# A change to a kernel

A Trainium2 kernel in raw Bass. Each change is traced through the code before it is run; then its result is given, and at the end why.

## The inputs

From the reference program:

~~~python
kernel_name = 'mk_seq_preln_d1_jaxref_r2_c3e78d'
~~~

The reference program's inputs, by name, type and shape:

~~~text
L0_attn_x: float32 [2, 8192, 512]
L0_attn_Wq: float32 [512, 512]
L0_attn_bq: float32 [512]
L0_attn_Wk: float32 [512, 512]
L0_attn_bk: float32 [512]
L0_attn_Wv: float32 [512, 512]
L0_attn_bv: float32 [512]
L0_attn_Wg1: float32 [512, 16]
L0_attn_bg1: float32 [16]
L0_attn_Wg2: float32 [16, 512]
L0_attn_bg2: float32 [512]
L0_ffn_router_w: float32 [64, 512]
L0_ffn_w_gate: float32 [64, 512, 384]
L0_ffn_w_up: float32 [64, 512, 384]
L0_ffn_w_down: float32 [64, 384, 512]
L0_ffn_ws_gate_up: float32 [512, 768]
L0_ffn_ws_down: float32 [384, 512]
~~~

## The kernel

This version passes the check below. Parts that the changes do not touch are left out, as marked.

~~~python
import math
from contextlib import ExitStack
import concourse.bass as bass
from concourse import mybir
ACT = mybir.ActivationFunctionType
ALU = mybir.AluOpType
AX = mybir.AxisListType
f32, f32r, bf16, i32 = mybir.dt.float32, mybir.dt.float32r, mybir.dt.bfloat16, mybir.dt.int32
P = 128
DIM = 512
KC = DIM // P
H, D = 16, 32
C = 64
HC = C // 2
# ... lines 15 to 17 left out
NTOK = BATCH * LEN
TB = 256
NT = TB // P
NCH = TB // C
NBLK = NTOK // TB
E, TOPK, CAP = 64, 8, 256
F = 384
# ... lines 25 to 29 left out
SCALE = 1.0 / math.sqrt(D)
# ... lines 31 to 33 left out
WPART = KC * F
# ... lines 35 to 44 left out
        self.sem, self.n, self.early = sem, n, early
    def after(self, block, k):
        return self.early + self.n * block + k + 1
class Turn:
    def __init__(self, pair, odd):
        self.pair, self.odd = pair, odd
    def value(self, event, k=None, back=0):
        k = event.n - 1 if k is None else k
        return self.pair * (2 * event.n) + event.after(self.odd - back, k)
    def next(self, n=1):
        return Turn(self.pair, self.odd + n)
    @property
    def buf(self):
        return self.odd % 2
# ... lines 59 to 70 left out
def apart(engine, done):
    engine.sem_inc(done, 1)
def phase_tokens(nc, x_rows, Wq, bq, Wk, bk, Wv, bv, Wg1, bg1, Wg2, bg2, router_w, ws_gate_up,
                 ws_down, out_rows, norm_rows, table_dram):
    ctx = ExitStack()
    with ctx:
        def sb(name, shape, dt=f32):
            return ctx.enter_context(nc.sbuf_tensor(name, shape, dt))
        def sem(name):
            return ctx.enter_context(nc.semaphore(name))
        ident = sb("ident", [P, P])
        causal = sb("causal", [P, C])
        decay_mask = sb("decay_mask", [P, P])
        seg_start = sb("seg_start", [P, TB])
        before = sb("before", [P, P], bf16)
# ... lines 86 to 88 left out
        keep = sb("keep", [P, NBLK + 1])
        wq, wk, wv = ([sb(f"{n}{i}", [P, KC, DIM], f32r) for i in "hl"] for n in ("wq", "wk", "wv"))
        wsgu = [sb(f"wsgu{i}", [P, KC, 2 * F], f32r) for i in "hl"]
        wsd = [sb(f"wsd{i}", [P, FC, DIM], f32r) for i in "hl"]
        wg1 = [sb(f"wg1{i}", [P, KC, GP], f32r) for i in "hl"]
# ... lines 94 to 99 stand in the diff
        b1h = sb("b1h", [GP, 1])
        b2 = sb("b2", [P, KC])
        b2h = sb("b2h", [P, KC])
        nowhere = sb("nowhere", [P, SLOTS // P], i32)
        X = [sb(f"X{i}", [P, NT, DIM]) for i in range(2)]
# ... lines 105 to 109 left out
        XN = sb("XN", [P, NT, DIM])
        XT = [sb(f"XT{i}", [P, KC, TB], f32r) for i in "hl"]
# ... lines 112 to 114 left out
        AL = sb("AL", [P, KC, TB])
        EX = sb("EX", [P, KC, TB])
        QT = [sb(f"QT{i}", [P, KC, TB]) for i in range(2)]
        KT = [sb(f"KT{i}", [P, KC, TB]) for i in range(2)]
        QD = sb("QD", [P, KC, TB])
# ... lines 120 to 134 stand in the diff
        X2 = sb("X2", [P, NT, DIM])
        st2 = sb("st2", [P, NT, 6])
# ... lines 137 to 143 left out
        PB = sb("PB", [P, NT, E])
# ... lines 145 to 147 left out
        RP = sb("RP", [P, NT, E])
# ... lines 149 to 158 left out
        toki = sb("toki", [P, NT], i32)
        TG = sb("TG", [P, TB])
# ... lines 161 to 169 stand in the diff
        consts_done = sem("consts_done")
        gate_clear = sem("gate_clear")
        weights_in = sem("weights_in")
        table_clear = sem("table_clear")
        rw_turned = sem("rw_turned")
        rw_ready = sem("rw_ready")
# ... lines 176 to 188 stand in the diff
        slots_used = event("slots_used")
        var1_ready = event("var1_ready")
# ... lines 191 to 195 left out
        xl_ready = event("xl_ready", 2)
# ... lines 197 to 202 left out
        q_filled = event("q_filled", 2)
        q_ready = event("q_ready", 4)
        k_filled = event("k_filled", 2)
        k_ready = event("k_ready", 4)
# ... lines 207 to 210 left out
        qd_ready = event("qd_ready")
        kd_ready = event("kd_ready")
        v_filled = event("v_filled", 2)
        v_ready = event("v_ready", 2)
        ktok_filled = event("ktok_filled", 2)
        ktok_ready = event("ktok_ready", 2)
# ... lines 217 to 229 stand in the diff
        w_ready = event("w_ready", 4)
        ot_filled = event("ot_filled", 4)
        ot_evac = event("ot_evac", 4)
        at_filled = event("at_filled", 2)
        x2_ready = event("x2_ready", 2)
        var2_ready = event("var2_ready", 2)
# ... lines 236 to 238 left out
        x2h_ready = event("x2h_ready", 2)
        x2l_ready = event("x2l_ready", 2)
# ... lines 241 to 258 left out
        READ = {"DK": (dk_used, 0), "G1": (g1_tanh, 1),
                "Qa": (q_ready, 1), "Qb": (q_ready, 3), "G2a": (th_ready, 1), "G2b": (th_ready, 3),
                "Ka": (k_ready, 1), "Kb": (k_ready, 3), "ATr0": (x2_ready, 0), "ATr1": (x2_ready, 1),
                "V0": (v_ready, 0), "V1": (v_ready, 1), "KTok0": (ktok_ready, 0), "KTok1": (ktok_ready, 1),
# ... lines 263 to 275 stand in the diff
            rows = src.rearrange("(c p) n -> p c n", p=P)
            for i, (high, low) in enumerate(zip(pieces_of(w[0], chunks, width), pieces_of(w[1], chunks, width))):
                st = stages[len(staged)]
                st = (st[:, :, :].rearrange("p a b -> p (a b)")[:, 0:chunks * TB].rearrange("p (c n) -> p c n", c=chunks))
                staged.append((st, high, low, rows[:, :, i * TB:(i + 1) * TB]))
        wg1_f = XR[:, 1, 0:KC * GP].rearrange("p (c n) -> p c n", c=KC)
        rw = XR[0:E, 0, 0:DIM]
        staged.append((wg1_f, wg1[0][:, :, :], wg1[1][:, :, :], None))
        WEIGHT_DMAS = 8
        piece_in = [sem(f"piece_in{i}") for i in range(len(staged) - 1)]
        def heads(half, r=None):
            return [(4 * g + q, g, q) for g in (2 * half, 2 * half + 1) for q in range(4) if r in (None, q)]
        block = ctx.enter_context(nc.Block())
        @block.sync
        def _(sp):
            def load_x(t):
                sp.dma_start(X[t.buf][:, :, :], x_rows[t.pair * 2 + t.odd, :, :, :]).then_inc(x_loaded.sem, 16)
            sp.wait_ge(begun, 1)
            load_x(Turn(0, 0))
            for (dst, _, _, src), come in zip(staged[:-1], piece_in):
                sp.dma_start(dst, src).then_inc(come, 16)
            sp.wait_ge(gate_clear, 1)
            sp.dma_start(wg1_f[:, :, 0:GH], Wg1.rearrange("(c p) n -> p c n", p=P)).then_inc(weights_in, 16)
            sp.dma_start(wg2[0:GH, :], Wg2).then_inc(weights_in, 16)
            sp.dma_start(rw, router_w).then_inc(weights_in, 16)
            for dst, src in ((bq4, bq), (bk4, bk), (b2, bg2)):
                sp.dma_start(dst[:, :], src.rearrange("(c p) -> p c", p=P)).then_inc(weights_in, 16)
# ... lines 303 to 315 stand in the diff
                sp.wait_ge(x2_ready.sem, t.value(x2_ready))
                if last:
# ... lines 318 to 324 stand in the diff
                sp.dma_start(out_rows[t.pair * 2 + t.odd, :, :, :], X2[:, :, :]).then_inc(out_stored.sem, 16)
            with sp.Fori(0, NBLK // 2 - 1) as pair:
                for odd in range(2):
                    turn(Turn(pair, odd), False)
            end = NBLK // 2 - 1
# ... lines 330 to 336 stand in the diff
        def _(pool):
            links = [0]
            def link(ins):
                links[0] += 1
                ins.then_inc(pool_chain, 1)
                pool.wait_ge(pool_chain, links[0])
# ... lines 343 to 352 left out
            link(nc.gpsimd.memset(causal[:, :], 0.0))
            for h in range(2):
# ... lines 355 to 361 stand in the diff
                                             fill=0.0, base=0, pattern=[[0, 2], [1, C]], channel_multiplier=-1))
            link(nc.gpsimd.memset(before[:, :], 1.0))
# ... lines 364 to 383 left out
            def bc(ap, n):
                return ap.unsqueeze(2).to_broadcast([ap.shape[0], ap.shape[1], n])
            def decayed_q(t):
                pool.wait_ge(q_ready.sem, t.value(q_ready))
                pool.wait_ge(inverted.sem, t.value(inverted))
                pool.wait_ge(ot_filled.sem, t.value(ot_filled, back=1))
                apart(pool, pool_apart)
                nc.gpsimd.tensor_tensor(QD[:, :, :], QT[t.buf][:, :, :], EX[:, :, :], ALU.mult).then_inc(qd_half.sem, 1)
                pool.wait_ge(qd_half.sem, t.value(qd_half))
                apart(pool, pool_apart)
                first = QD[:, :, :].rearrange("p c (n s) -> p (c n) s", s=C)[:, :, 0:HC]
                r = AL[:, :, :].rearrange("p c (n s) -> p (c n) s", s=C)[:, :, HC - 1]
                nc.gpsimd.tensor_tensor(first, first, bc(r, HC), ALU.mult).then_inc(qd_ready.sem, 1)
# ... lines 397 to 403 stand in the diff
                pool.wait_ge(kd_half.sem, t.value(kd_half))
                apart(pool, pool_apart)
                first = KD[:, :, :].rearrange("p c (n s) -> p (c n) s", s=C)[:, :, 0:HC]
                m = FS[t.buf][:, :, :, 0].rearrange("p c n -> p (c n)")
                nc.gpsimd.tensor_tensor(first, first, bc(m, HC), ALU.mult).then_inc(kd_ready.sem, 1)
# ... lines 409 to 434 left out
        def _(act):
            def normalise(t):
                act.wait_ge(shift1_ready.sem, t.value(shift1_ready))
                act.wait_ge(xt_filled.sem, t.value(xt_filled, back=1))
                for k in range(NT):
                    ins = nc.scalar.activation(XN[:, k, :], X[t.buf][:, k, :], ACT.Identity, bias=sh1[:, k:k + 1],
                                               scale=rs1[:, k:k + 1])
                ins.then_inc(xn_ready.sem, 1)
            def xt_evac(t):
# ... lines 444 to 450 stand in the diff
                act.wait_ge(s1_ready.sem, t.value(s1_ready, back=1))
                nc.scalar.activation(t1[:, :], bank_of("G1")[0:GP, 0:TB], ACT.Tanh, bias=b1h[:, :], scale=0.5).then_inc(g1_tanh.sem, 1)
                nc.scalar.activation(z1[:, :], bank_of("G1")[0:GP, 0:TB], ACT.Identity, bias=b1[:, :], scale=1.0).then_inc(g1_tanh.sem, 1)
            def gate2(t, k):
                act.wait_ge(g2_filled.sem, t.value(g2_filled, k))
                if k == 0:
                    act.wait_ge(kd_ready.sem, t.value(kd_ready, back=1))
                for m in (2 * k, 2 * k + 1):
                    nc.scalar.activation(AL[:, m, :], bank_of("G2a" if k == 0 else "G2b")[:, (m % 2) * TB:(m % 2 + 1) * TB],
                                         ACT.Tanh, bias=b2h[:, m:m + 1], scale=0.25).then_inc(th_ready.sem, 1)
# ... lines 461 to 478 stand in the diff
                    act.wait_ge(at_filled.sem, t.value(at_filled, back=1))
                nc.scalar.activation(OTs[u // 2][:, 2 * (u % 2):2 * (u % 2) + 2, :],
                                     ot_bank[:, 0:2 * P].rearrange("p (a b) -> p a b", a=2),
                                     ACT.Copy).then_inc(ot_evac.sem, 1)
            def x2t(t):
                act.wait_ge(v_filled.sem, t.next().value(v_filled))
                for k in range(2):
                    act.wait_ge(x2t_filled.sem, t.value(x2t_filled, k))
                    nc.scalar.activation(XT[0][:, 2 * k:2 * k + 2, :], bank_of("X2Ta" if k == 0 else "X2Tb")[:, :]
                                         .rearrange("p (a b) -> p a b", a=2), ACT.Copy).then_inc(x2h_ready.sem, 1)
            def hidden_high(t, m):
# ... lines 490 to 492 left out
                nc.scalar.activation(HT[0][:, m, :], WG[:, :], ACT.Copy).then_inc(hh_ready.sem, 1)
# ... lines 494 to 497 left out
            def router_exp(t):
                act.wait_ge(logits_shifted.sem, t.value(logits_shifted))
                nc.scalar.activation(PB[:, :, :], LG[:, :, :], ACT.Exp).then_inc(router_exped.sem, 1)
            def gu(t, m):
# ... lines 502 to 506 left out
                nc.scalar.activation(TG[:, :], bank_of(f"GU{m}")[:, 0:TB], ACT.Tanh, scale=0.5).then_inc(gu_tanh.sem, 1)
            for i, (piece, high, _, _) in enumerate(staged):
# ... lines 509 to 512 left out
                    act.wait_ge(rw_turned, 1)
                nc.scalar.activation(high, piece, ACT.Copy).then_inc(w_high, 1)
# ... lines 515 to 525 stand in the diff
            xt_evac(t)
            gate1(t)
# ... lines 528 to 573 left out
        def _(pe):
            seen = []
            def take(job, t, jobs):
                at = jobs.index(job)
# ... lines 578 to 644 left out
            def state_updates(t, odd, jobs=JOBS):
                o = t if jobs is PROJECT else t.next()
                pe.wait_ge(ktok_ready.sem, o.value(ktok_ready))
                pe.wait_ge(v_ready.sem, o.value(v_ready))
# ... lines 649 to 654 left out
                rows = slice(C * odd, C * odd + C)
                for c in range(odd, NCH, 2):
                    for h in range(H):
                        g, r = divmod(h, 4)
                        col = (c * KC + g) * D
                        last = nc.tensor.matmul(b[D * r:D * r + D, col:col + D],
# ... lines 661 to 706 stand in the diff
                if u == 0:
                    pe.wait_ge(xl_ready.sem, t.next().value(xl_ready, 1))
                for hp in range(4):
                    last = nc.tensor.transpose(pt_bank[:, hp * P:(hp + 1) * P],
                                               PR[u % 2][:, 2 * hp:2 * hp + 2, :].rearrange("p a b -> p (a b)"), ident[:, :])
                last.then_inc(pt_filled.sem, 1)
# ... lines 713 to 748 stand in the diff
                for g in range(KC):
                    last = nc.tensor.transpose(b[:, g * P:(g + 1) * P], OTs[tile][:, g, :], ident[:, :])
# ... lines 751 to 802 left out
            pe.wait_ge(consts_done, 1)
            pe.wait_ge(weights_in, 16 * WEIGHT_DMAS)
# ... lines 805 to 811 stand in the diff
                xt(first, k)
            gate1(first, PROJECT)
            project(first, 0, wq, q_filled, ("Qa", "Qb"), PROJECT)
            for k in range(2):
                gate2(first, k, PROJECT)
            project(first, 1, wq, q_filled, ("Qa", "Qb"), PROJECT)
# ... lines 818 to 823 left out
            pe.wait_ge(v_ready.sem, first.value(v_ready))
            pe.wait_ge(ktok_ready.sem, first.value(ktok_ready))
            for odd in range(2):
                state_updates(first, odd, PROJECT)
            for k in range(2):
                xt(first.next(), k)
# ... lines 830 to 858 stand in the diff
                    values(t, 0, chunks=(2, 3))
# ... lines 860 to 882 left out
                    down(t, 1, (1, 2))
# ... lines 884 to 890 stand in the diff
                links[0] += 1
                t = links[1]
                dve.wait_ge(dve_chain, links[0] if t is None else t.pair * (2 * LINKS) + (START + t.odd * LINKS + links[0]))
            v = nc.vector
            def bc(ap, n):
                return ap.unsqueeze(2).to_broadcast([ap.shape[0], ap.shape[1], n])
            def mid(ap, n):
                return ap.unsqueeze(1).to_broadcast([ap.shape[0], n, ap.shape[1]])
            def segs(ap):
                return ap.rearrange("p c (s t) -> p (c s) t", t=HC)
            def norm1(t):
                dve.wait_ge(x_loaded.sem, t.value(x_loaded))
                for k in range(NT):
                    ins = v.bn_stats(st1[:, k, :], X[t.buf][:, k, :])
                link(ins)
                apart(dve, dve_apart)
                for k in range(NT):
                    ins = v.bn_aggr(mv1[:, k, :], st1[:, k, :])
# ... lines 909 to 918 left out
            def decays(t):
                dve.wait_ge(al_ready.sem, t.value(al_ready))
                dve.wait_ge(qd_ready.sem, t.value(qd_ready, back=1))
                v.memset(segs(EX[:, :, :])[:, :, 0:1], 0.0)
                link(v.tensor_copy(segs(EX[:, :, :])[:, :, 1:HC], segs(AL[:, :, :])[:, :, 0:HC - 1]))
                for m in range(KC):
                    ins = v.tensor_tensor_scan(EX[:, m, :], EX[:, m, :], seg_start[:, :], 0.0, ALU.mult, ALU.add)
                link(ins)
                link(v.tensor_tensor(AL[:, :, :], EX[:, :, :], AL[:, :, :], ALU.mult))
            def products(t):
                v.tensor_copy(FS[t.buf][:, :, :, :].rearrange("p c n a -> p (c n a)"),
                              segs(AL[:, :, :])[:, :, HC - 1]).then_inc(fs_ready.sem, 1)
                dve.wait_ge(fs_ready.sem, t.value(fs_ready))
            def inverse(t, m):
                ins = v.reciprocal(AL[:, m, :], AL[:, m, :])
                if m == KC - 1:
                    ins.then_inc(inverted.sem, 1)
                else:
                    link(ins)
            def values(t, k):
                dve.wait_ge(v_filled.sem, t.value(v_filled, k))
# ... lines 940 to 946 stand in the diff
                dve.wait_ge(ot_filled.sem, t.value(ot_filled, back=1))
                for c in chunks:
                    mid_f, end_f = FS[t.buf][:, :, c, 0], FS[t.buf][:, :, c, 1]
                    if c == 0:
                        ins = v.scalar_tensor_tensor(R[:, c, :, :], S[:, :, :], keep[:, bass.ds(t.pair * 2 + t.odd, 1)],
                                                     bc(mid_f, D), ALU.mult, ALU.mult)
                    else:
                        ins = v.tensor_tensor(R[:, c, :, :], S[:, :, :], bc(mid_f, D), ALU.mult)
                    ins.then_inc(r_ready.sem, 1)
                    dve.wait_ge(r_ready.sem, t.value(r_ready, c))
                    dk = bank_of("DK")[:, c * P:(c + 1) * P].rearrange("p (g e) -> p g e", g=KC)
                    ins = v.tensor_tensor(U[:, :, :], R[:, c, :, :], dk, ALU.add)
                    if c == NCH - 1:
                        ins.then_inc(dk_used.sem, 1)
                        dve.wait_ge(dk_used.sem, t.value(dk_used))
                    else:
# ... lines 963 to 987 stand in the diff
                if u >= 2:
                    dve.wait_ge(ot_filled.sem, t.value(ot_filled, u - 2))
                else:
                    dve.wait_ge(ot_filled.sem, t.value(ot_filled, back=1))
                v.tensor_tensor(WT[u % 2][:, :, :], pt_bank[:, :].rearrange("p (n k) -> p n k", k=P), AM[u % 2][:, :, :],
                                ALU.add).then_inc(w_ready.sem, 1)
            def residual(t, k):
# ... lines 995 to 997 left out
                v.tensor_tensor(X2[:, k, :], bank_of(f"ATr{k}")[:, :], X[t.buf][:, k, :], ALU.add).then_inc(x2_ready.sem, 1)
# ... lines 999 to 1015 left out
            def route_b(t):
# ... lines 1017 to 1021 left out
                for k in range(NT):
                    ins = v.max(top[:, k, :], PB[:, k, :])
                link(ins)
                apart(dve, dve_apart)
                for k in range(NT):
                    ins = v.match_replace(RP[:, k, :], top[:, k, :], PB[:, k, :], -1.0)
# ... lines 1028 to 1035 left out
            def route_c(t):
# ... lines 1037 to 1047 left out
                for k in range(NT):
                    ins = v.max(key8[:, k, :], T1[:, k, :])
# ... lines 1050 to 1052 left out
                v.tensor_scalar(slot8[:, :, :], key8[:, :, :], -1.0, float(NOWHERE), ALU.mult, ALU.add).then_inc(slots_ready.sem, 1)
                dve.wait_ge(slots_ready.sem, t.value(slots_ready))
                link(v.tensor_scalar(tokf[:, :], tokf[:, :], float(TB), None, ALU.add))
# ... lines 1056 to 1069 stand in the diff
                b = bank_of(f"GU{m}")
                link(v.scalar_tensor_tensor(WG[:, :], TG[:, :], 1.0, b[:, 0:TB], ALU.add, ALU.mult))
                v.scalar_tensor_tensor(WG[:, :], WG[:, :], 0.5, b[:, TB:2 * TB], ALU.mult, ALU.mult).then_inc(gu_ready.sem, 1)
            def hidden_low(t, m):
# ... lines 1074 to 1076 left out
                    dve.wait_ge(dn_filled.sem, t.value(dn_filled, back=1))
                v.tensor_tensor(HT[1][:, m, :], WG[:, :], HT[0][:, m, :].bitcast(f32), ALU.subtract).then_inc(hl_ready.sem, 1)
# ... lines 1079 to 1085 stand in the diff
            dve.wait_ge(consts_made, 1)
            for i, (piece, high, low, _) in enumerate(staged):
# ... lines 1088 to 1090 left out
                v.tensor_tensor(low, piece, high.bitcast(f32), ALU.subtract).then_inc(w_low, 1)
            dve.wait_ge(weights_in, 16 * WEIGHT_DMAS)
            dve.wait_ge(rw_ready, 1)
            v.tensor_tensor(rwT[1][:, :, :], bank[0][:, 0:KC * E].rearrange("p (a b) -> p a b", a=KC),
                            rwT[0][:, :, :].bitcast(f32), ALU.subtract).then_inc(w_low, 1)
# ... lines 1096 to 1111 left out
            with dve.Fori(0, NBLK // 2) as pair:
                for odd in range(2):
                    t = Turn(pair, odd)
                    n = t.next()
# ... lines 1116 to 1133 stand in the diff
                    softmax_b(t, 3)
                    norm2(t, 0)
                    weights(t, 3)
                    inverse(n, 1)
# ... lines 1138 to 1159 left out
def phase_experts(nc, w_gate, w_up, w_down, out_flat, norm_dram, table_dram):
    ctx = ExitStack()
    with ctx:
        def sb(name, shape, dt=f32):
            return ctx.enter_context(nc.sbuf_tensor(name, shape, dt))
        def sem(name):
            return ctx.enter_context(nc.semaphore(name))
# ... lines 1167 to 1183 left out
        bank = [ctx.enter_context(nc.psum_tensor(f"ebank{i}", [P, 512], f32)) for i in range(7)]
        TURN, HID, DOWN = (0, 1), (2, 3, 4), (5, 6)
        primed = []
        def event(name, n=1):
            primed.append(Event(sem(name), n, n))
            return primed[-1]
        ident_made = sem("ident_made")
        table_in = sem("table_in")
        pool_apart = sem("pool_apart2")
# ... lines 1193 to 1203 left out
        xl_ready = event("xl_ready", 2)
# ... lines 1205 to 1215 left out
        def _(sp):
# ... lines 1217 to 1235 left out
        def _(pool):
# ... lines 1237 to 1289 left out
        def _(act):
# ... lines 1291 to 1323 left out
        def _(pe):
# ... lines 1325 to 1333 left out
            with pe.Fori(0, E // 2) as pair:
                for odd in range(2):
# ... lines 1336 to 1338 left out
                    for m in range(FC):
                        pe.wait_ge(hf_ready.sem, t.value(hf_ready, m, back=1))
                        for a in range(2):
                            for c in range(KC):
                                at = a * WPART + c * F + m * P
# ... lines 1344 to 1350 left out
                    for m, k in ((0, 0), (1, 0), (0, 1), (1, 1), (2, 0), (2, 1)):
# ... lines 1352 to 1355 left out
                        at = 2 * WPART + m * DIM
# ... lines 1357 to 1363 left out
        def _(dve):
# ... lines 1365 to 1380 left out
            def xl(t):
                for k in range(ST):
                    dve.wait_ge(xh_ready.sem, t.value(xh_ready, k))
                    part = slice(k * P, (k + 1) * P)
# ... lines 1385 to 1439 left out
~~~

## The check

Each version is built for the chip and then run in the instruction-level simulator with its race detector on. The run must end, and the outputs must be finite and agree with the reference within bounds. A version can fail by a data race, a semaphore race, a deadlock, NaN or inf, wrong values, a read of memory that it has not written, or a refusal by the build. The simulator fills memory that was never written with NaN and refuses most reads of bytes that still belong to an earlier tile.

## Change 1, to the kernel above

~~~diff
--- before.py
+++ after.py
@@ -94,6 +94,7 @@
         wg2 = sb("wg2", [GP, DIM])
         rwT = [sb(f"rwT{i}", [P, KC, E], f32r) for i in "hl"]
         bq4 = sb("bq4", [P, KC])
+        bq4s = sb("bq4s", [P, KC])
         bk4 = sb("bk4", [P, KC])
         bvb = sb("bvb", [P, DIM])
         b1 = sb("b1", [GP, 1])
@@ -120,15 +121,14 @@
         KD = sb("KD", [P, KC, TB])
         FS = [sb(f"FS{i}", [P, KC, NCH, 2]) for i in range(2)]
         V = sb("V", [P, NT, DIM])
-        V2 = sb("V2", [P, NT, DIM])
         KTok = sb("KTok", [P, NT, DIM])
         S = sb("S", [P, KC, D])
         U = sb("U", [P, KC, D])
         R = sb("R", [P, NCH, KC, D])
-        MX = sb("MX", [P, 8])
+        MX = [sb(f"MX{i}", [P, 8]) for i in range(2)]
         PR = [sb(f"PR{i}", [P, 8, C]) for i in range(2)]
-        SU = sb("SU", [P, 8])
-        RU = sb("RU", [P, 8])
+        SU = [sb(f"SU{i}", [P, 8]) for i in range(2)]
+        RU = [sb(f"RU{i}", [P, 8]) for i in range(2)]
         AM = [sb(f"AM{i}", [P, 4, P]) for i in range(2)]
         WT = [sb(f"WT{i}", [P, 4, P]) for i in range(2)]
         OTs = [sb(f"OTs{i}", [P, KC, P]) for i in range(2)]
@@ -161,9 +161,8 @@
         WG = sb("WG", [P, TB])
         HT = [sb(f"HT{i}", [P, FC, TB], f32r) for i in "hl"]
         bank = [ctx.enter_context(nc.psum_tensor(f"bank{i}", [P, 512], f32)) for i in range(GB)]
-        s_bank = ctx.enter_context(nc.psum_tensor("s_bank", [P, 512], f32))
+        sa = ctx.enter_context(nc.psum_tensor("sa", [P, 2, 512], f32))
         pt_bank = ctx.enter_context(nc.psum_tensor("pt_bank", [P, 512], f32))
-        a_bank = ctx.enter_context(nc.psum_tensor("a_bank", [P, 512], f32))
         ot_bank = ctx.enter_context(nc.psum_tensor("ot_bank", [P, 512], f32))
         begun = sem("begun")
         consts_made = sem("consts_made")
@@ -176,13 +175,12 @@
         w_high = sem("w_high")
         w_low = sem("w_low")
         pool_chain = sem("pool_chain")
-        pe_apart, dve_apart, pool_apart, sp_apart = (sem(f"{e}_apart") for e in ("pe", "dve", "pool", "sp"))
+        pe_apart, dve_apart, pool_apart = (sem(f"{e}_apart") for e in ("pe", "dve", "pool"))
         primed = []
         def event(name, n=1):
             primed.append(Event(sem(name), n, n))
             return primed[-1]
         x_loaded = event("x_loaded", 16)
-        v_swapped = event("v_swapped", 32)
         rows_stored = event("rows_stored", 16)
         out_stored = event("out_stored", 16)
         scattered = Event(sem("scattered"), 16 * TOPK * NT, 0)
@@ -217,13 +215,10 @@
         dk_filled = event("dk_filled", 2)
         r_ready = event("r_ready", 4)
         dk_used = event("dk_used")
-        s_rows = event("s_rows", 12)
-        a_rows = event("a_rows", 12)
-        s_filled = event("s_filled", 4)
-        s_masked = event("s_masked", 4)
-        a_filled = event("a_filled", 4)
+        a_first = event("a_first", 4)
+        scored = event("scored", 4)
         a_masked = event("a_masked", 4)
-        shifted = event("shifted", 4)
+        max_ready = event("max_ready", 4)
         exped = event("exped", 4)
         p_ready = event("p_ready", 4)
         pt_filled = event("pt_filled", 4)
@@ -263,13 +258,14 @@
                 "X2Ta": (x2l_ready, 0), "X2Tb": (x2l_ready, 1), "RL": (lt_ready, 0),
                 "RLT": (logits_shifted, 0), "GU0": (gu_ready, 0),
                 "GU1": (gu_ready, 1), "GU2": (gu_ready, 2), "DN0": (out_ready, 0), "DN1": (out_ready, 1)}
-        XT_BANK = (s_bank, pt_bank)
+        XT_BANK = (sa[:, 0, :], pt_bank[:, :])
+        S_COLS, A_COLS = slice(0, 4 * C), slice(4 * C, 8 * C)
         POS_COLS = slice(2 * P, 2 * P + 3 * E)
         def bank_of(job):
             return bank[BANK_OF[job]]
         def pieces_of(w, chunks, width):
             return [w[:, 0:chunks, i:i + TB] for i in range(0, width, TB)]
-        stages = [QT[0], QT[1], KT[0], KT[1], QD, KD, V, V2, KTok, AL, EX]
+        stages = [QT[0], QT[1], KT[0], KT[1], QD, KD, V, X2, KTok, AL, EX]
         staged = []
         for w, src, chunks, width in ((wq, Wq, KC, DIM), (wk, Wk, KC, DIM), (wv, Wv, KC, DIM),
                                       (wsgu, ws_gate_up, KC, 2 * F), (wsd, ws_down, FC, DIM)):
@@ -303,13 +299,6 @@
             sp.dma_start(b1[0:GH, :], bg1.rearrange("(p o) -> p o", o=1)).then_inc(weights_in, 16)
             sp.dma_start(bvb[:, :], bv.rearrange("(o n) -> o n", o=1).to_broadcast([P, DIM])).then_inc(weights_in, 16)
             load_x(Turn(0, 1))
-            def swap_v(t):
-                sp.wait_ge(ot_filled.sem, t.value(ot_filled, back=1))
-                apart(sp, sp_apart)
-                sp.wait_ge(v_ready.sem, t.value(v_ready))
-                for a, b in ((0, C), (C, 0)):
-                    sp.dma_start(V2[a:a + C, :, :], V[b:b + C, :, :]).then_inc(v_swapped.sem, 16)
-            swap_v(Turn(0, 0))
             sp.wait_ge(consts_made, 1)
             sp.dma_start(table_dram.rearrange("(p c) o -> p (c o)", p=P), nowhere[:, :]).then_inc(table_clear, 16)
             def turn(t, last):
@@ -318,7 +307,6 @@
                     sp.dma_start(X[t.buf][:, :, :], x_rows[0, :, :, :]).then_inc(x_loaded.sem, 16)
                 else:
                     load_x(Turn(t.pair, t.odd + 2))
-                swap_v(t.next())
                 sp.wait_ge(rows_ready.sem, t.value(rows_ready))
                 sp.dma_start(norm_rows[t.pair * 2 + t.odd, :, :, :], XR[:, :, :]).then_inc(rows_stored.sem, 16)
                 sp.wait_ge(out_ready.sem, t.value(out_ready))
@@ -330,7 +318,6 @@
             for odd in range(2):
                 turn(Turn(end, odd), True)
             sp.wait_ge(x_loaded.sem, 16 * (NBLK + 3))
-            sp.wait_ge(v_swapped.sem, 32 * (NBLK + 2))
             sp.wait_ge(rows_stored.sem, 16 * (NBLK + 1))
             sp.wait_ge(out_stored.sem, 16 * (NBLK + 1))
         @block.gpsimd
@@ -355,7 +342,7 @@
                 link(nc.gpsimd.affine_select(out=causal[h * C:(h + 1) * C, :], in_=causal[h * C:(h + 1) * C, :],
                                              compare_op=ALU.is_ge, fill=NEG, base=0, pattern=[[-1, C]],
                                              channel_multiplier=1))
-            link(nc.gpsimd.memset(decay_mask[:, :], 1.0))
+            link(nc.gpsimd.memset(decay_mask[:, :], math.sqrt(D)))
             for h in range(2):
                 link(nc.gpsimd.affine_select(out=decay_mask[h * C:(h + 1) * C, :],
                                              in_=decay_mask[h * C:(h + 1) * C, :], compare_op=ALU.is_gt,
@@ -397,7 +384,7 @@
             def decayed_k(t):
                 pool.wait_ge(k_ready.sem, t.value(k_ready))
                 pool.wait_ge(inverted.sem, t.value(inverted))
-                pool.wait_ge(a_filled.sem, t.value(a_filled, back=1))
+                pool.wait_ge(scored.sem, t.value(scored, back=1))
                 pool.wait_ge(ktok_filled.sem, t.value(ktok_filled, back=1))
                 apart(pool, pool_apart)
                 nc.gpsimd.tensor_tensor(KD[:, :, :], KT[t.buf][:, :, :], AL[:, :, :], ALU.mult).then_inc(kd_half.sem, 1)
@@ -444,7 +431,7 @@
                 act.wait_ge(gu_filled.sem, t.value(gu_filled, back=2))
                 for k in range(2):
                     act.wait_ge(xt_filled.sem, t.value(xt_filled, k))
-                    nc.scalar.activation(XT[0][:, 2 * k:2 * k + 2, :], XT_BANK[k][:, :].rearrange("p (a b) -> p a b", a=2),
+                    nc.scalar.activation(XT[0][:, 2 * k:2 * k + 2, :], XT_BANK[k].rearrange("p (a b) -> p a b", a=2),
                                          ACT.Copy).then_inc(xh_ready.sem, 1)
             def gate1(t):
                 act.wait_ge(g1_filled.sem, t.value(g1_filled))
@@ -461,18 +448,23 @@
             def alpha(t):
                 act.wait_ge(th_ready.sem, t.value(th_ready))
                 nc.scalar.activation(AL[:, :, :], AL[:, :, :], ACT.Copy, bias=0.55, scale=0.45).then_inc(al_ready.sem, 1)
-            def qk_evac(t, k, filled, ready, dst, bias, names):
+            def qk_evac(t, k, filled, ready, dst, bias, scale, names):
                 act.wait_ge(filled.sem, t.value(filled, k))
                 for m in (2 * k, 2 * k + 1):
                     nc.scalar.activation(dst[t.buf][:, m, :], bank_of(names[k])[:, (m % 2) * TB:(m % 2 + 1) * TB],
-                                         ACT.Identity, bias=bias[:, m:m + 1], scale=1.0).then_inc(ready.sem, 1)
+                                         ACT.Identity, bias=bias[:, m:m + 1], scale=scale).then_inc(ready.sem, 1)
             def ktok_evac(t, k):
                 act.wait_ge(ktok_filled.sem, t.value(ktok_filled, k))
                 act.wait_ge(dk_filled.sem, t.value(dk_filled, back=1))
-                nc.scalar.activation(KTok[:, k, :], bank_of(f"KTok{k}")[:, :], ACT.Copy).then_inc(ktok_ready.sem, 1)
+                nc.scalar.activation(KTok[:, k, :], bank_of(f"KTok{k}")[:, :], ACT.Copy,
+                                     scale=math.sqrt(D)).then_inc(ktok_ready.sem, 1)
             def exp(t, u):
-                act.wait_ge(shifted.sem, t.value(shifted, u))
-                nc.scalar.activation(PR[u % 2][:, :, :], PR[u % 2][:, :, :], ACT.Exp, scale=SCALE).then_inc(exped.sem, 1)
+                b = u % 2
+                act.wait_ge(max_ready.sem, t.value(max_ready, u))
+                for j in range(8):
+                    ins = nc.scalar.activation(PR[b][:, j, :], PR[b][:, j, :], ACT.Exp, bias=MX[b][:, j:j + 1], scale=1.0,
+                                               accum_out=SU[b][:, j:j + 1])
+                ins.then_inc(exped.sem, 1)
             def ot(t, u):
                 act.wait_ge(ot_filled.sem, t.value(ot_filled, u))
                 if u % 2 == 0:
@@ -515,11 +507,12 @@
             nc.scalar.activation(rwT[0][:, :, :], bank[0][:, 0:KC * E].rearrange("p (a b) -> p a b", a=KC), ACT.Copy).then_inc(rw_ready, 1)
             nc.scalar.mul(b1h[:, :], b1[:, :], 0.5).then_inc(rw_ready, 1)
             nc.scalar.mul(b2h[:, :], b2[:, :], 0.5).then_inc(rw_ready, 1)
-            act.wait_ge(rw_ready, 3)
+            nc.scalar.mul(bq4s[:, :], bq4[:, :], SCALE).then_inc(rw_ready, 1)
+            act.wait_ge(rw_ready, 4)
             def q_evac(t, k):
-                qk_evac(t, k, q_filled, q_ready, QT, bq4, ("Qa", "Qb"))
+                qk_evac(t, k, q_filled, q_ready, QT, bq4s, SCALE, ("Qa", "Qb"))
             def k_evac(t, k):
-                qk_evac(t, k, k_filled, k_ready, KT, bk4, ("Ka", "Kb"))
+                qk_evac(t, k, k_filled, k_ready, KT, bk4, 1.0, ("Ka", "Kb"))
             act.wait_ge(w_low, len(staged) + 1)
             t = Turn(0, 0)
             normalise(t)
@@ -661,46 +654,43 @@
                                                 KTok[rows, c // 2, h * D:(h + 1) * D],
                                                 V[rows, c // 2, h * D:(h + 1) * D], start=True, stop=True)
                 last.then_inc(dk_filled.sem, 1)
-            def scores(t, u, groups=range(4)):
+            def scores(t, u):
                 tile, half = divmod(u, 2)
-                if u == 0 and 0 in groups:
-                    pe.wait_ge(qd_ready.sem, t.value(qd_ready))
-                    pe.wait_ge(kd_ready.sem, t.value(kd_ready))
-                if 0 in groups:
-                    pe.wait_ge(s_masked.sem, t.value(s_masked, u - 1))
-                    pe.wait_ge(a_masked.sem, t.value(a_masked, u - 1))
-                    if u == 0:
-                        pe.wait_ge(xl_ready.sem, t.next().value(xl_ready, 0))
                 q, k, qd, kd = QT[t.buf], KT[t.buf], QD, KD
-                for r in groups:
-                    rows = slice(D * r, D * r + D)
-                    if r:
-                        pe.wait_ge(s_rows.sem, t.value(s_rows, 3 * u + r - 1))
-                    apart(pe, pe_apart)
-                    for h, g, _ in heads(half, r):
-                        n = h - 8 * half
-                        for cc in range(2):
-                            at = (2 * tile + cc) * C
-                            last_s = nc.tensor.matmul(s_bank[C * cc:C * cc + C, n * C:n * C + C], q[rows, g, at:at + C],
-                                                      k[rows, g, at:at + C], start=True, stop=True)
-                    if r == 3:
-                        last_s.then_inc(s_filled.sem, 1)
-                    else:
-                        last_s.then_inc(s_rows.sem, 1)
-                    if r:
-                        pe.wait_ge(a_rows.sem, t.value(a_rows, 3 * u + r - 1))
-                        apart(pe, pe_apart)
-                    for h, g, _ in heads(half, r):
-                        n = h - 8 * half
+                def inter(rs):
+                    for gl in range(2):
                         for cc in range(2):
                             at = (2 * tile + cc) * C
                             for kh in range(2):
-                                part = C * (n % 2) + HC * kh
-                                col = (n // 2) * P + C * cc
-                                last_a = nc.tensor.matmul(a_bank[part:part + HC, col + HC * kh:col + C],
-                                                          kd[rows, g, at + HC * kh:at + HC * kh + HC],
-                                                          qd[rows, g, at + HC * kh:at + C], start=True, stop=True)
-                    last_a.then_inc(a_filled.sem if r == 3 else a_rows.sem, 1)
+                                for r in rs:
+                                    rows, g = slice(D * r, D * r + D), 2 * half + gl
+                                    part = C * cc + HC * kh
+                                    col = A_COLS.start + (2 * (r // 2) + gl) * C
+                                    last = nc.tensor.matmul(sa[part:part + HC, r % 2, col + HC * kh:col + C],
+                                                            kd[rows, g, at + HC * kh:at + HC * kh + HC],
+                                                            qd[rows, g, at + HC * kh:at + C], start=True, stop=True)
+                    return last
+                def intra():
+                    for gl in range(2):
+                        for cc in range(2):
+                            at = (2 * tile + cc) * C
+                            for r in range(4):
+                                rows, g = slice(D * r, D * r + D), 2 * half + gl
+                                part = C * (r % 2)
+                                col = S_COLS.start + (2 * gl + cc) * C
+                                nc.tensor.matmul(sa[part:part + C, r // 2, col:col + C], q[rows, g, at:at + C],
+                                                 k[rows, g, at:at + C], start=True, stop=True)
+                if u == 0:
+                    pe.wait_ge(qd_ready.sem, t.value(qd_ready))
+                    pe.wait_ge(kd_ready.sem, t.value(kd_ready))
+                    pe.wait_ge(xl_ready.sem, t.next().value(xl_ready, 0))
+                pe.wait_ge(a_masked.sem, t.value(a_masked, u - 1))
+                apart(pe, pe_apart)
+                inter((0, 1)).then_inc(a_first.sem, 1)
+                intra()
+                pe.wait_ge(a_first.sem, t.value(a_first, u))
+                apart(pe, pe_apart)
+                inter((2, 3)).then_inc(scored.sem, 1)
             def turn_probs(t, u):
                 pe.wait_ge(p_ready.sem, t.value(p_ready, u))
                 pe.wait_ge(w_ready.sem, t.value(w_ready, u - 1) if u else t.value(w_ready, back=1))
@@ -713,36 +703,33 @@
             def outputs(t, u):
                 tile, half = divmod(u, 2)
                 pe.wait_ge(w_ready.sem, t.value(w_ready, u))
-                if u == 0:
-                    pe.wait_ge(v_swapped.sem, t.value(v_swapped))
                 if u % 2 == 0:
                     pe.wait_ge(r_ready.sem, t.value(r_ready, 2 * tile + 1))
                 pe.wait_ge(ot_evac.sem, t.value(ot_evac, u - 1))
                 if u == 0:
                     pe.wait_ge(pos_used.sem, t.value(pos_used, back=1))
                 apart(pe, pe_apart)
-                started = set()
-                for h2 in range(2):
-                    rows = slice(C * h2, C * h2 + C)
-                    for h, g, r in heads(half):
-                        if h % 2 != h2:
-                            continue
-                        for cc in range(2):
-                            v = V if h2 == cc else V2
-                            col = (g - 2 * half) * P + C * cc
-                            nc.tensor.matmul(ot_bank[D * r:D * r + D, col:col + C], v[rows, tile, h * D:(h + 1) * D],
-                                             WT[u % 2][rows, (h - 8 * half) // 2, C * cc:C * cc + C],
-                                             start=r not in started, stop=False, skip_group_check=True)
-                            started.add(r)
-                for r in range(4):
-                    for h, g, _ in heads(half, r):
-                        for cc in range(2):
-                            c = 2 * tile + cc
-                            col = (g - 2 * half) * P + C * cc
-                            last = nc.tensor.matmul(ot_bank[D * r:D * r + D, col:col + C], R[D * r:D * r + D, c, g, :],
-                                                    QD[D * r:D * r + D, g, c * C:(c + 1) * C],
-                                                    start=False, stop=True, skip_group_check=True)
-                last.then_inc(ot_filled.sem, 1)
+                def intra(cc):
+                    rows = slice(C * cc, C * cc + C)
+                    for gl in range(2):
+                        for r in range(4):
+                            h, pair = 4 * (2 * half + gl) + r, 2 * (r // 2) + gl
+                            col = gl * P + C * cc
+                            last = nc.tensor.matmul(ot_bank[D * r:D * r + D, col:col + C], V[rows, tile, h * D:(h + 1) * D],
+                                                    WT[u % 2][rows, pair, C * (r % 2):C * (r % 2) + C],
+                                                    start=(cc == 0 and gl == 0), stop=(cc == 1), skip_group_check=True)
+                    return last
+                intra(0)
+                for cc in range(2):
+                    c = 2 * tile + cc
+                    for gl in range(2):
+                        g = 2 * half + gl
+                        col = gl * P + C * cc
+                        for r in range(4):
+                            nc.tensor.matmul(ot_bank[D * r:D * r + D, col:col + C], R[D * r:D * r + D, c, g, :],
+                                             QD[D * r:D * r + D, g, c * C:(c + 1) * C],
+                                             start=False, stop=(cc == 0), skip_group_check=True)
+                intra(1).then_inc(ot_filled.sem, 1)
             def turn_out(t, tile):
                 b = take(f"ATr{tile}", t, JOBS)
                 pe.wait_ge(ot_evac.sem, t.value(ot_evac, 2 * tile + 1))
@@ -805,7 +792,7 @@
             for c in range(KC):
                 last = nc.tensor.transpose(bank[0][:, c * E:(c + 1) * E], rw[:, c * P:(c + 1) * P], ident[0:E, 0:E])
             last.then_inc(rw_turned, 1)
-            pe.wait_ge(rw_ready, 3)
+            pe.wait_ge(rw_ready, 4)
             pe.wait_ge(w_low, len(staged) + 1)
             first = Turn(0, 0)
             for k in range(2):
@@ -830,29 +817,25 @@
             with pe.Fori(0, NBLK // 2) as pair:
                 for odd in range(2):
                     t = Turn(pair, odd)
-                    scores(t, 0, (0, 1))
+                    scores(t, 0)
                     gate1(t)
-                    scores(t, 0, (2, 3))
                     project(t, 0, wq, q_filled, ("Qa", "Qb"))
-                    scores(t, 1, (0, 1))
+                    scores(t, 1)
                     gate2(t, 0)
                     turn_probs(t, 0)
                     project(t, 0, wk, k_filled, ("Ka", "Kb"), parts=(0,))
-                    scores(t, 1, (2, 3))
                     gate2(t, 1)
                     outputs(t, 0)
                     project(t, 0, wk, k_filled, ("Ka", "Kb"), parts=(1,))
-                    scores(t, 2, (0, 1))
+                    scores(t, 2)
                     project(t, 1, wq, q_filled, ("Qa", "Qb"), parts=(0,))
                     turn_probs(t, 1)
-                    scores(t, 2, (2, 3))
                     project(t, 1, wq, q_filled, ("Qa", "Qb"), parts=(1,))
                     outputs(t, 1)
                     project(t, 1, wk, k_filled, ("Ka", "Kb"), parts=(0,))
-                    scores(t, 3, (0, 1))
+                    scores(t, 3)
                     values(t, 0, chunks=(0, 1))
                     turn_probs(t, 2)
-                    scores(t, 3, (2, 3))
                     project(t, 1, wk, k_filled, ("Ka", "Kb"), parts=(1,))
                     turn_out(t, 0)
                     outputs(t, 2)
@@ -884,7 +867,7 @@
                     positions(t)
         @block.vector
         def _(dve):
-            LINKS = 51
+            LINKS = 47
             links = [0, None]
             def link(ins):
                 ins.then_inc(dve_chain, 1)
@@ -940,7 +923,6 @@
                 if k == 0:
                     dve.wait_ge(ot_filled.sem, t.value(ot_filled, back=1))
                     dve.wait_ge(dk_filled.sem, t.value(dk_filled, back=1))
-                    dve.wait_ge(v_swapped.sem, t.value(v_swapped, back=1))
                 v.tensor_tensor(V[:, k, :], bank_of(f"V{k}")[:, :], bvb[:, :], ALU.add).then_inc(v_ready.sem, 1)
             def state(t, chunks):
                 dve.wait_ge(dk_filled.sem, t.value(dk_filled))
@@ -963,25 +945,25 @@
                         link(ins)
                     link(v.tensor_tensor(S[:, :, :], U[:, :, :], bc(end_f, D), ALU.mult))
             def softmax_a(t, u):
-                dve.wait_ge(s_filled.sem, t.value(s_filled, u))
-                pr = PR[u % 2][:, :, :]
+                b = u % 2
+                dve.wait_ge(scored.sem, t.value(scored, u))
                 if u >= 2:
                     dve.wait_ge(pt_filled.sem, t.value(pt_filled, u - 2))
                 else:
                     dve.wait_ge(pt_filled.sem, t.value(pt_filled, back=1))
-                v.tensor_tensor(pr, s_bank[:, :].rearrange("p (n k) -> p n k", k=C), mid(causal[:, :], 8),
-                                ALU.add).then_inc(s_masked.sem, 1)
-                dve.wait_ge(s_masked.sem, t.value(s_masked, u))
-                link(v.tensor_reduce(MX[:, :], pr, AX.X, ALU.max))
-                v.tensor_tensor(pr, pr, bc(MX[:, :], C), ALU.subtract).then_inc(shifted.sem, 1)
-                dve.wait_ge(a_filled.sem, t.value(a_filled, u))
-                v.tensor_tensor(AM[u % 2][:, :, :], a_bank[:, :].rearrange("p (n k) -> p n k", k=P),
-                                mid(decay_mask[:, :], 4), ALU.mult).then_inc(a_masked.sem, 1)
+                mask = causal[:, :].unsqueeze(1).unsqueeze(1).to_broadcast([P, 2, 4, C])
+                link(v.tensor_tensor(PR[b][:, :, :].rearrange("p (x n) k -> p x n k", x=2),
+                                     sa[:, :, S_COLS].rearrange("p x (n k) -> p x n k", k=C), mask, ALU.add))
+                v.tensor_reduce(MX[b][:, :], PR[b][:, :, :], AX.X, ALU.max, negate=True).then_inc(max_ready.sem, 1)
+                later = decay_mask[:, 0:C].unsqueeze(1).unsqueeze(1).to_broadcast([P, 2, 4, C])
+                v.tensor_tensor(AM[b][:, :, :].rearrange("p n (x k) -> p x n k", x=2),
+                                sa[:, :, A_COLS].rearrange("p x (n k) -> p x n k", k=C), later,
+                                ALU.mult).then_inc(a_masked.sem, 1)
             def softmax_b(t, u):
+                b = u % 2
                 dve.wait_ge(exped.sem, t.value(exped, u))
-                link(v.tensor_reduce(SU[:, :], PR[u % 2][:, :, :], AX.X, ALU.add))
-                link(v.reciprocal(RU[:, :], SU[:, :]))
-                v.tensor_tensor(PR[u % 2][:, :, :], PR[u % 2][:, :, :], bc(RU[:, :], C), ALU.mult).then_inc(p_ready.sem, 1)
+                link(v.reciprocal(RU[b][:, :], SU[b][:, :]))
+                v.tensor_tensor(PR[b][:, :, :], PR[b][:, :, :], bc(RU[b][:, :], C), ALU.mult).then_inc(p_ready.sem, 1)
             def weights(t, u):
                 dve.wait_ge(pt_filled.sem, t.value(pt_filled, u))
                 dve.wait_ge(a_masked.sem, t.value(a_masked, u))
@@ -1056,14 +1038,14 @@
             def low_part(filled, ready, t, k, source):
                 dve.wait_ge(filled.sem, t.value(filled, k))
                 half = slice(2 * k, 2 * k + 2)
-                v.tensor_tensor(XT[1][:, half, :], source[:, :].rearrange("p (a b) -> p a b", a=2),
+                v.tensor_tensor(XT[1][:, half, :], source.rearrange("p (a b) -> p a b", a=2),
                                 XT[0][:, half, :].bitcast(f32), ALU.subtract).then_inc(ready.sem, 1)
             def xt_low(t):
                 for k in range(2):
                     low_part(xh_ready, xl_ready, t, k, XT_BANK[k])
             def x2t_low(t):
                 for k in range(2):
-                    low_part(x2h_ready, x2l_ready, t, k, bank_of("X2Ta" if k == 0 else "X2Tb"))
+                    low_part(x2h_ready, x2l_ready, t, k, bank_of("X2Ta" if k == 0 else "X2Tb")[:, :])
             def hidden(t, m):
                 dve.wait_ge(gu_tanh.sem, t.value(gu_tanh, m))
                 dve.wait_ge(hl_ready.sem, t.value(hl_ready, m - 1) if m else t.value(hl_ready, back=1))
@@ -1079,7 +1061,7 @@
             def total(t, k):
                 dve.wait_ge(dn_filled.sem, t.value(dn_filled, k))
                 v.tensor_tensor(X2[:, k, :], bank_of(f"DN{k}")[:, :], X2[:, k, :], ALU.add).then_inc(out_ready.sem, 1)
-            v.memset(a_bank[:, :], 0.0)
+            v.memset(sa[:, :, :], 0.0)
             v.memset(carry[:, :], 0.0)
             v.memset(S[:, :, :], 0.0).then_inc(consts_done, 1)
             dve.wait_ge(consts_done, 1)
@@ -1116,18 +1098,19 @@
                     links[0], links[1] = 0, t
                     softmax_a(t, 0)
                     silu1(n)
+                    state(t, (0, 1))
                     softmax_b(t, 0)
-                    state(t, (0, 1))
+                    state(t, (2,))
                     weights(t, 0)
                     softmax_a(t, 1)
-                    state(t, (2, 3))
+                    state(t, (3,))
+                    decays(n)
                     softmax_b(t, 1)
-                    decays(n)
                     products(n)
                     weights(t, 1)
                     softmax_a(t, 2)
+                    inverse(n, 0)
                     softmax_b(t, 2)
-                    inverse(n, 0)
                     weights(t, 2)
                     softmax_a(t, 3)
                     residual(t, 0)
~~~

### Trace

1. Hunks in order.
 - New `bq4s`; `V2` dropped; `MX`, `SU`, `RU` doubled.
 - `s_bank` and `a_bank` become two-bank `sa`.
 - `sp_apart`, `v_swapped`, `s_rows`, `a_rows`, `s_filled`, `s_masked`, `a_filled`, `shifted` go; `a_first`, `scored`, `max_ready` come.
 - `XT_BANK[0]` is `sa[:, 0, :]`; column ranges S 0:256 and A 256:512; `X2` is a staging buffer.
 - `swap_v` and its waits go. `decay_mask` is filled with sqrt(D). `decayed_k` waits `scored`.
 - Q is scaled by `SCALE`, KTok by sqrt(D). Exp becomes eight activations with bias and `accum_out`. `rw_ready` now counts 4.
 - `scores` and `outputs` are rewritten; PE and DVE loops are reordered; `LINKS` goes from 51 to 47.
 - `softmax_a` and `softmax_b` are rewritten; the initial memset covers `sa`.

2. Layout of S. `intra` of `scores` writes bank r//2, partitions 64*(r%2)+query, column (2*gl+cc)*64+key. `PR` index is 4*(r//2)+2*gl+cc. `turn_probs` transposes slots 2hp and 2hp+1, so hp=2*(r//2)+gl and the result has partition cc*64+key and column (r%2)*64+query.

3. Layout of A. `inter` writes partition 64*cc+32*kh+key, bank r%2, column 256+(2*(r//2)+gl)*64+query. `AM` is written through "p n (x k) -> p x n k", with n=2*(r//2)+gl and x=r%2. That equals the layout of step 2, so `WT` adds matching elements. `outputs` reads `WT[u % 2][rows, pair, C * (r % 2):...]` with pair=2*(r//2)+gl and `V[rows, tile, ...]` for rows 64*cc. Chunk cc's tokens sit in those rows, so `V2` has no remaining purpose.

4. Unwritten corner of A: for kh=1, queries 0 to 31 are never written by matmul. `v.memset(sa[:, :, :], 0.0)` initialises it, and later the XT transposes put finite values there in bank 0. The mask is zero where query does not exceed key, so the product is 0, not NaN. `pe.wait_ge(consts_done, 1)` puts the memset before every XT transpose.

5. Scaling. QT carries 1/sqrt(D), and its bias carries it through `bq4s`. Softmax gets q·k·SCALE, and exp uses scale 1.0 with the negated maximum. A is multiplied by sqrt(D) through the mask. The state path uses KTok times sqrt(D), hence S and R do too, against QD with 1/sqrt(D). The factors cancel. `bq4s` is written before `act.wait_ge(rw_ready, 4)`, and only ACT reads it.

6. Softmax hazards. The mask add is linked before the reduction; `max_ready` then releases ACT. The eighth activation increments `exped`, and the Trainium skill's PSUM page states that the ScalarE queue is strict FIFO. `MX[b]` is rewritten at u after `softmax_b(u-2)` waited for `exped(u-2)`. At u=0, buffer 0 was last used at u=2 of the previous turn, also waited for. `SU[b]` is rewritten only after `max_ready(u)`, which follows the linked reciprocal of u-2. `RU[b]`'s last reader is complete by the `pt_filled` wait.

7. Operand legality. The DVE reads of `sa` span two banks, with one PSUM input and an SBUF mask. Three free dims in `AM` fit a three-dim pattern. The instruction writes SBUF in fp32.

8. Link count. Old `softmax_a` linked once and so does the new one; `softmax_b` falls from two to one. Four calls give 51-4=47. Splitting `state` into (0,1), (2,), (3,) changes no link, since links are per chunk.

9. Is `v_ready` lost to `outputs` with the `v_swapped` wait? `state_updates` for turn n runs on PE in turn n-1 and waits `v_ready` of n, or does so in the prologue for the first turn. `values` on DVE still waits `ot_filled` and `dk_filled` before overwriting V. SP's final waits lose only the swap.

10. PE row tiles in `scores`. In `inter((0, 1))`, row tile 0 writes only bank 0 and row tile 1 only bank 1. In `intra`, row tiles 0 and 1 share bank 0 but in quadrants 0-1 and 2-3; 2 and 3 do likewise in bank 1. `inter((2, 3))` reuses bank × quadrants of `inter((0, 1))` from other rows, in the same 32×32 shape, and `pe.wait_ge(a_first.sem, t.value(a_first, u))` orders them. `inter` against `intra` meets in one quadrant with different shapes, 32×32 against 32×64. The collision that the skill reports for two TensorE writes is between row tiles "of one tiling mode".

11. PE row tiles in `outputs`. `intra(0)` uses rows 0-63 and `intra(1)` rows 64-127, both with M=32 into all four quadrants of `ot_bank`, and no semaphore stands between them. Can they be in flight together? Sixteen R matmuls in the 32×32 mode lie between. They accumulate into the columns both groups write, and PE matmuls start and complete in program order. The old order already went from V rows 0-63 on quadrant 2 to R rows 64-95 on quadrant 2 without a wait, so that kind of mode change is not new. What is new is the same-mode pair around it. The skill does not say that a mode change drains the array, so this remains the main doubt.

12. Flags in `outputs`. For each r, gl=0 with cc=0 starts and clears the bank in quadrant r. The gl=1 cc=0 columns find clear bits and overwrite; R accumulates for cc=0 and overwrites for cc=1; `intra(1)` accumulates on cc=1. Sums are right.

13. Reuse of `sa`. `scores(u)` waits `a_masked(u-1)`, incremented after both DVE reads. At u=0 it also waits `xl_ready(.., 0)`, the last read of XT in bank 0. The waits of `xt` itself are left out. `decayed_k` waits `scored(back=1)`, whose increment comes after every read of KD.

14. Deadlock. `decays(n)` now precedes `softmax_b(1)`. It needs `al_ready`, hence `gate2(1)` on PE, which follows `turn_probs(0)`. That needs `p_ready(0)`, already issued by DVE. `scores(1)` needs only `a_masked(0)`. `outputs(0)` needs `w_ready(0)`, also earlier. `exp(1)` needs `max_ready(1)`, given before `decays`. No printed cycle appears; ACT's loop order is left out.

15. `X2` as staging has the 1024 elements that `V2` had. It is first rewritten by `residual`, far after the `w_low` waits.

16. Weighing: layouts, scales, counters and buffer reuse close. The riskiest access is `intra(1)` on `ot_bank` after `intra(0)`, kept apart only by the R matmuls (`R[D * r:D * r + D, c, g, :]`) in another mode. If it fails, a PSUM conflict is the likeliest form. The forecast is a pass.

Verdict before the run: it passes the check (chance of passing: 68 in 100).

### Result

The version failed with a data race.

~~~text
PsumBankConflict: PSUM bank conflict (core 0): PE WRITE(ot_bank) and the earlier PE WRITE(ot_bank) both use PSUM bank 7, partitions 0-31, and nothing orders them: the earlier instruction is PE instruction #385 and engine PE is only synchronized with PE instructions through #366. PSUM collision: two Tensor Engine matmuls from different row tiles (stationary operands at SBUF partitions 0 and 64, tiling mode 64x32) write the same PSUM bank quadrant (partitions 0-31 and 0-31) without ordering. The PE array runs different row tiles of one tiling mode concurrently; on trn2 this is NRT error 1004 (PSUM_COLLISION) at 4 or more fp32 columns per matmul and silently wrong sums at 1-2 columns.
Prior Instruction I-1342 :  PE Matmult out=[dt.float32@ot_bank_set+128:[[512, 32], [1, 64]]] in=[dt.float32@WT0_set+128:[[512, 64], [1, 64]], dt.float32@V_set+128:[[1024, 64], [1, 32]]] start_tensor_calc=False stop_tensor_calc=False tile_size=(64, 32) tile_position=(0, 0) 
Current Instruction I-1362 :  PE Matmult out=[dt.float32@ot_bank_set+64:[[512, 32], [1, 64]]] in=[dt.float32@WT0_set+32768:[[512, 64], [1, 64]], dt.float32@V_set+65536:[[1024, 64], [1, 32]]] start_tensor_calc=False stop_tensor_calc=True tile_size=(64, 32) tile_position=(64, 0) 
~~~

## Trying a fix

Step 11 named this pair as its main doubt. The prior write, at `tile_position=(0, 0)`, is from `intra(0)`; the current one, at `(64, 0)`, from `intra(1)`. Both are 64x32 writes to bank 7, partitions 0-31. A completion wait between the groups is needed.

~~~diff
--- before.py
+++ after.py
@@ -217,4 +217,5 @@
         dk_used = event("dk_used")
         a_first = event("a_first", 4)
+        o_first = event("o_first", 4)
         scored = event("scored", 4)
         a_masked = event("a_masked", 4)
@@ -720,5 +721,5 @@
                                                     start=(cc == 0 and gl == 0), stop=(cc == 1), skip_group_check=True)
                     return last
-                intra(0)
+                intra(0).then_inc(o_first.sem, 1)
                 for cc in range(2):
                     c = 2 * tile + cc
@@ -730,4 +731,6 @@
                                              QD[D * r:D * r + D, g, c * C:(c + 1) * C],
                                              start=False, stop=(cc == 0), skip_group_check=True)
+                pe.wait_ge(o_first.sem, t.value(o_first, u))
+                apart(pe, pe_apart)
                 intra(1).then_inc(ot_filled.sem, 1)
             def turn_out(t, tile):
~~~

The last matmul of `intra(0)` now signals `o_first`, and `intra(1)` starts only after it, so the two row tiles cannot overlap. The event counts four per turn, like `a_first`, and the wait cannot deadlock because its producer is earlier on PE. The main risks are a later fault that the stop at PE instruction #385 hid, in the reordered loops or the new softmax, and left-out priming code. A pass is the likelier outcome. Chance of passing: 80 in 100.

The patched version passed the check.

The run confirms that the order supplied by `o_first` clears the report, and that no later fault stops this version in the simulator; the patched version was not run on a chip. The try misread one number: PE instruction #385 is the earlier write, from `intra(0)`, and the report came at the later write, I-1362, from `intra(1)`. The wait cures the fault: it stands between the last matmul of `intra(0)` and the first of `intra(1)`, and lets the R matmuls go ahead. It gives up any overlap of the two V groups. A wait before the R matmuls would order them too, but hold those back as well.

## Why change 1 failed

The Trainium skill's PSUM page gives the rule: two TensorE writes from different row tiles of one tiling mode must not reach one bank × quadrant at the same time, disjoint columns included, and software must order them.

Before the change `if h % 2 != h2` protected these lines: even r took rows 0-63 and odd r rows 64-127, so the two row tiles wrote different quadrants.

On a chip the page reports error 1004 for such writes at 4 or more columns; here there are 64. Whether the sixteen R matmuls keep the groups apart there was not run, so harm is possible but unproved.

The trace in hindsight. Step 11 found the exact pair and asked the right question, then left it as a "doubt" beside the R matmuls and "PE matmuls start and complete in program order". The Trainium skill's tensor engine page also says that matmuls on different row groups run concurrently, so program order alone does not keep the writes of two such matmuls out of the same cycle. Step 10 had already seen `pe.wait_ge(a_first.sem, t.value(a_first, u))` between same-mode row tiles in `scores`; `outputs` has the same pattern and had no such wait. That contrast was in print.

Step 11's comparison with the old order covered only a change of mode. It did not ask how the old V matmuls of h2=0 and h2=1 kept their same-mode row tiles apart. The change removed that split by quadrant, as `intra` takes all four r for each `cc`. Step 16 named the right access and form of failure, yet forecast a pass.

To carry over. When matmuls of one row-tiled group are regrouped, list row tile against bank × quadrant for each tiling mode; same-mode pairs from different row tiles that write one bank × quadrant need a wait or an explicit drain between them, and matmuls of another mode in between do not count as one for this checker.
